# A change to a kernel

A Trainium2 kernel in raw Bass. Each change is traced through the code before it is run; then its result is given, and at the end why.

## The inputs

The reference program's inputs, by name, type and shape:

~~~text
L0_attn_hidden_states: float32 [4, 1024, 256]
L0_attn_w_q: float32 [64, 256]
L0_attn_w_k: float32 [64, 256]
L0_attn_w_v: float32 [64, 256]
L0_attn_w_o: float32 [256, 64]
L0_attn_gate: float32 [1]
L0_attn_memory: float32 [64, 64]
L0_attn_memory_norm: float32 [64]
L0_ffn_gate_w: float32 [2, 256]
L0_ffn_w1: float32 [2, 256, 1024]
L0_ffn_b1: float32 [2, 1024]
L0_ffn_w2: float32 [2, 1024, 256]
L0_ffn_b2: float32 [2, 256]
L0_ffn_sw1: float32 [256, 1024]
L0_ffn_sb1: float32 [1024]
L0_ffn_sw2: float32 [1024, 256]
L0_ffn_sb2: float32 [256]
L0_c: float32 [4, 256]
L0_wmod: float32 [256, 1536]
L1_attn_W_qkv: float32 [256, 768]
L1_attn_b_qkv: float32 [768]
L1_attn_W_out: float32 [256, 256]
L1_attn_b_out: float32 [256]
L1_ffn_router_w: float32 [256, 16]
L1_ffn_router_b: float32 [16]
L1_ffn_w_gate: float32 [16, 256, 352]
L1_ffn_w_up: float32 [16, 256, 352]
L1_ffn_w_down: float32 [16, 352, 256]
L1_ffn_sw_gate: float32 [256, 352]
L1_ffn_sw_up: float32 [256, 352]
L1_ffn_sw_down: float32 [352, 256]
L1_c: float32 [4, 256]
L1_wmod: float32 [256, 1536]
~~~

## The kernel

This version passes the check below. Parts that the changes do not touch are left out, as marked.

~~~python
from contextlib import ExitStack
import concourse.bass as bass
from concourse import mybir
F32 = mybir.dt.float32
F32R = mybir.dt.float32r
BF16 = mybir.dt.bfloat16
U32 = mybir.dt.uint32
ALU = mybir.AluOpType
ACT = mybir.ActivationFunctionType
AX = mybir.AxisListType
P = 128
B, S, D = 4, 1024, 256
# ... lines 13 to 15 left out
NT = B * NC
# ... lines 17 to 21 left out
WIN, STEP = 64, 32
# ... lines 23 to 26 left out
SLOTS = E1 * CAP
# ... lines 28 to 31 left out
NSLOT = SLOTS // P
# ... lines 33 to 95 left out
def mod_columns(pe, o, wm, scb, tiles):
    for i, jt in enumerate(tiles):
# ... lines 98 to 101 left out
def mod_rows(pe, Y, wm, scb, j, m):
    for b in range(B):
        for t_ in range(T2):
            ins = pe.matmul(Y[0:m, b // 2, (b % 2) * D:(b % 2 + 1) * D], scb[:, b, t_:t_ + 1].to_broadcast([P, m]),
# ... lines 106 to 127 left out
        ins = v.bn_stats(ln.st[:, b, :], x[:, b, c, 0:D])
# ... lines 129 to 131 left out
        ins = v.bn_aggr(ln.mv[:, b, :], ln.st[:, b, :])
# ... lines 133 to 149 left out
        ins = v.tensor_scalar(xn[:, b, :], x[:, b, c, 0:D], ln.mv[:, b, 0:1], ln.y[:, b:b + 1], ALU.subtract, ALU.mult)
# ... lines 151 to 159 left out
def modulate(act, dst, X, mod, scale, shift):
    for b in range(B):
        for t in range(T2):
            ins = act.activation(dst[:, t, b * P:(b + 1) * P], X[:, t, b * P:(b + 1) * P], ACT.Identity,
                                 bias=mod[:, shift, t, b:b + 1], scale=mod[:, scale, t, b:b + 1])
# ... lines 165 to 169 left out
def layer0(nc, sb, sem, a, k, X, Y, dram):
    with ExitStack() as s:
# ... lines 172 to 202 left out
        place, down_place = t("place", [P, NT]), t("down_place", [P, NT])
# ... lines 204 to 234 left out
        for e in range(3):
# ... lines 236 to 240 left out
            for g in range(T2):
                hs = slice(g * HT0 // 2, (g + 1) * HT0 // 2)
# ... lines 243 to 254 left out
        G = Steps("mhalf ident0 ident causal0 causalf tri0 tri trib causal zerob onesb ipos place")
# ... lines 256 to 258 left out
        an, av, ap, aa, at = sems("norma_vec", "attn_vec", "norma_pool", "attn_act", "attn_pe")
# ... lines 260 to 270 left out
        FA = Steps([n for i in range(HT0) for n in (f"relu{i}", f"hi{i}")])
# ... lines 272 to 282 left out
        bs = [slice(b * P, (b + 1) * P) for b in range(B)]
        aug = [slice(b * (DM + 1), (b + 1) * (DM + 1)) for b in range(B)]
        dm = [slice(b * DM, (b + 1) * DM) for b in range(B)]
# ... lines 286 to 293 left out
        def _(sp):
# ... lines 295 to 309 left out
            sp.wait_ge(at, AT(NC - 1, "state"))
# ... lines 311 to 329 left out
        def _(pool):
# ... lines 331 to 368 left out
            pool.tensor_copy(place[:], ipos[:]).then_inc(sp_, 1)
# ... lines 370 to 394 left out
        def _(act):
# ... lines 396 to 398 left out
            def xn_a(c):
                act.wait_ge(an, AN(c, "nb"))
                reach(act, at, AT(c - 1, "v"))
                for b in range(B):
                    ins = act.activation(xa[:, b], x[:, b, c, 0:D], ACT.Identity, bias=lna.nb[:, b:b + 1], scale=lna.y[:, b:b + 1])
                ins.then_inc(aa, 1)
            def h_a(c):
                act.wait_ge(at, AT(c, "xT"))
                modulate(act, hT, X, mod, 1, 0).then_inc(aa, 1)
            def sigma_a(c):
                act.wait_ge(at, AT(c, "qk"))
                reach(act, at, AT(c - 1, "state"))
                act.activation(ex[:], X[:, 3], ACT.Relu, scale=-1.0).then_inc(aa, 1)
                act.activation(sg[:], X[:, 3], ACT.Relu).then_inc(aa, 1)
                act.wait_ge(aa, AA(c, "neg"))
                act.activation(ex[:], ex[:], ACT.Exp, scale=-1.0).then_inc(aa, 1)
            def v_a(c):
                act.wait_ge(at, AT(c, "v"))
                act.wait_ge(sv, SV(0, "vones"))
                reach(act, at, AT(c - 1, "state"))
# ... lines 419 to 425 left out
            def xn_b(c):
# ... lines 427 to 429 left out
                for b in range(B):
                    ins = act.activation(hB[:, b], x[:, b, c, 0:D], ACT.Identity, bias=lnb.nb[:, b:b + 1], scale=lnb.y[:, b:b + 1])
# ... lines 432 to 469 left out
            act.activation(gv[:, 0:1], gcol[:], ACT.Exp, scale=-1.0).then_inc(sa, 1)
# ... lines 471 to 530 left out
        def _(v):
# ... lines 532 to 554 left out
            def scores(c):
                v.wait_ge(at, AT(c, "scores"))
                reach(v, at, AT(c - 1, "state"))
                if c == 0:
                    v.wait_ge(sp_, G(0, "causal"))
                v.tensor_tensor(amask, X[:, 3].rearrange("p (b q) -> p b q", b=B), causal.unsqueeze(1).to_broadcast([P, B, P]), ALU.mult).then_inc(av, 1)
                v.wait_ge(at, AT(c, "kT"))
                v.tensor_copy(ktok, X[:, 2, B * DM:2 * B * DM].rearrange("p (b d) -> p b d", b=B)).then_inc(av, 1)
            def combine(c):
                v.wait_ge(at, AT(c, "state"))
# ... lines 565 to 579 left out
                v.tensor_tensor(memn[:], mem[:, :, 0:DM], rd[:, 0, :].unsqueeze(2).to_broadcast([P, B, DM]), ALU.mult).then_inc(av, 1)
                reach(v, bt, BT(c - 1, "combT"))
                v.tensor_tensor(comb[:], loc[:, :, 0:DM], rd[:, 1, :].unsqueeze(2).to_broadcast([P, B, DM]), ALU.mult).then_inc(av, 1)
# ... lines 583 to 631 left out
            def low_b(c):
                for t_ in range(T2):
                    v.wait_ge(ba, BA(c, f"hi{t_}"))
                    v.tensor_tensor(hS[:, 1, t_], X[:, t_], hS[:, 0, t_].bitcast(F32), ALU.subtract).then_inc(bv, 1)
            def slot_b(c):
                j = slice(B * c, B * c + B)
# ... lines 638 to 640 left out
                v.tensor_tensor(slotf[:], place[:, j], X[:, 3, RANK:RANK + B], ALU.subtract).then_inc(sv_slot, 1)
# ... lines 642 to 644 left out
                if c == NC - 1:
# ... lines 646 to 648 left out
                    v.tensor_tensor(zslot[:], place[:, 0:1], n0f[:], ALU.add).then_inc(endv, 1)
                    v.wait_ge(av, AV(c, "comb"))
                    v.memset(zrow, 0.0).then_inc(endv, 1)
            def lo(c, i):
                v.wait_ge(fa, FA(c, f"hi{i}"))
# ... lines 654 to 690 left out
            v.tensor_tensor(wog[:], garow, woT.unsqueeze(1).to_broadcast([DM, B, D]), ALU.mult).then_inc(sv, 1)
            v.wait_ge(sp_, G(0, "place"))
            v.tensor_scalar(down_place[:], place[:], -1.0, float(S0 - 1), ALU.mult, ALU.add).then_inc(sv, 1)
            for c in TURNS:
                for i in range(HT0):
                    if isF(c if i else c - 1):
                        lo(c if i else c - 1, (i - 1) % HT0)
# ... lines 698 to 738 left out
            lo(NC - 1, HT0 - 1)
# ... lines 740 to 780 left out
        def _(pe):
            def turn_a(c):
# ... lines 783 to 789 left out
                ins.then_inc(at, 1)
            def qk_a(c):
# ... lines 792 to 798 left out
                ins.then_inc(at, 1)
            def v_a(c):
# ... lines 801 to 807 left out
                ins.then_inc(at, 1)
            def scores_a(c):
# ... lines 810 to 812 left out
                ins.then_inc(at, 1)
# ... lines 814 to 816 left out
                ins.then_inc(at, 1)
            def values_a(c):
# ... lines 819 to 825 left out
                ins.then_inc(at, 1)
# ... lines 827 to 829 left out
                ins.then_inc(at, 1)
# ... lines 831 to 833 left out
                ins.then_inc(at, 1)
# ... lines 835 to 863 left out
            def up(c, i):
# ... lines 865 to 873 left out
                cols = slice(i * P, (i + 1) * P)
# ... lines 875 to 916 left out
            for c in TURNS:
                for i in range(HT0):
# ... lines 919 to 947 left out
                    if c == NC - 2 and i == 5:
                        pe.wait_ge(low_w, NW)
                        pe.wait_ge(ba, BA(NC - 1, "combT"))
                        for o in range(2):
                            for h in range(HT0):
                                for j in range(2):
                                    ins = pe.matmul(X[:, 2, o * D:(o + 1) * D], rb1[:, o, h:h + 1].to_broadcast([P, P]), rw2[:, o, h, j].bitcast(F32),
# ... lines 955 to 1022 left out
def layer1_attention(nc, sb, sem, a, k, w, X, Y, dram, shared):
    with ExitStack() as s:
# ... lines 1025 to 1059 left out
        WV = Steps("lo hm par0 par1 gahalf gaabs ga wog bog gbhalf gbabs gb")
        WA, WT_ = Steps("hi sb cb"), Steps("ga gb sb cb")
# ... lines 1062 to 1065 left out
        PV, PA = Steps("even scores max sub sum recip prob pair0 pair1 pairsT attT"), Steps("exp diag")
        OV, OA, OT = Steps("zT z x"), Steps("zpairs"), Steps("z out")
        FV = Steps(LN_VEC + "scale h logits top topi kept".split())
# ... lines 1069 to 1085 left out
        def _(sp):
# ... lines 1087 to 1109 left out
            for b in range(B):
                sp.dma_start(dram["tokens"][b * S:(b + 1) * S, D:2 * D].rearrange("(c p) d -> p c d", p=P),
                             k["gbrow"][:, b:b + 1].to_broadcast([P, NC, D])).then_inc(gates_out, 16)
# ... lines 1113 to 1167 left out
        def _(act):
            def norm(c):
                act.wait_ge(nt, NT_(c, "xT"))
                for b in range(B):
                    for t_ in range(T2):
                        ins = act.activation(hT[:, t_, b, bass.ds(c * P, P)], Y[:, t_, b * P:(b + 1) * P], ACT.Identity,
                                             bias=mod[:, 0, t_, b:b + 1], scale=mod[:, 1, t_, b:b + 1])
# ... lines 1175 to 1185 left out
            def pairs(c):
                act.wait_ge(st, ST(c, "scores"))
                reach(act, pv, PV(c - 1, "scores"))
                for q in range(4):
                    part = slice(32 * q, 32 * q + 32)
                    ins = act.copy(raw[part], X[part].rearrange("p b (r n) -> p (b r) n", n=P)[:, :, part])
# ... lines 1192 to 1198 left out
            def exp(c):
                act.wait_ge(pv, PV(c, "sub"))
                act.activation(ex[:], sc[:], ACT.Exp, scale=HD ** -0.5).then_inc(pa, 1)
# ... lines 1202 to 1244 left out
        def _(v):
# ... lines 1246 to 1260 left out
            v.wait_ge(wa, WA(0, "hi"))
            v.tensor_tensor(w["qkvl"][:], qkv[:], w["qkvh"][:].bitcast(F32), ALU.subtract).then_inc(wv, 1)
            v.wait_ge(na, NA(1, "h"))
            def window(c):
                for i, first in ((0, STEP), (1, 0)):
                    v.wait_ge(sa, SA(c, f"win{i}"))
                    cols = slice(i * WIN, (i + 1) * WIN)
                    hi, lo = (win[:, j, :, :, cols].rearrange("p t b n -> p (t b) n") for j in range(2))
                    v.tensor_tensor(lo, hT[:].rearrange("p t b n -> p (t b) n")[:, :, bass.ds(c * WIN + first, WIN)],
                                    hi.bitcast(F32), ALU.subtract).then_inc(sv, 1)
            def projections(c):
                v.wait_ge(st, ST(c, "qk"))
                v.tensor_tensor(qk[:], X[:], w["bqk"][:].unsqueeze(1).to_broadcast([P, B, 2 * D]), ALU.add).then_inc(sv, 1)
            def less_max(c):
# ... lines 1275 to 1281 left out
                v.tensor_tensor(sc[:], sc[:], mx[:].unsqueeze(2).to_broadcast([P, R, HD]), ALU.subtract).then_inc(pv, 1)
            def softmax(c):
                v.wait_ge(pa, PA(c, "exp"))
                v.reduce_sum(sm[:], ex[:], AX.X).then_inc(pv, 1)
                v.wait_ge(pv, PV(c, "sum"))
                v.reciprocal(sm[:], sm[:]).then_inc(pv, 1)
                v.wait_ge(pv, PV(c, "recip"))
                v.tensor_tensor(ex[:], ex[:], sm[:].unsqueeze(2).to_broadcast([P, R, HD]), ALU.mult).then_inc(pv, 1)
# ... lines 1290 to 1311 left out
            def normed(c):
                norm_vector(v, lnf, fv, FV, c, x, xnf, fp, FP(c, "pow"), fv, FV(c - 1, "scale"))
            def modulated(c):
# ... lines 1315 to 1317 left out
                v.wait_ge(fv, FV(c, "scale"))
                v.tensor_tensor(h[:], h[:], w["sb"][:], ALU.add).then_inc(fv, 1)
            def logits(c):
                v.wait_ge(ft, FT_(c, "logits"))
                reach(v, fv, FV(c - 1, "kept"))
                v.tensor_tensor(lg[:], Y[:, 2, 0:B * E1].rearrange("p (b e) -> p b e", b=B),
                                w["rb"][:].unsqueeze(1).to_broadcast([P, B, E1]), ALU.add).then_inc(fv, 1)
# ... lines 1325 to 1348 left out
            for g in range(T2):
                ins = v.tensor_tensor(w["wog"][:, :, g, :], garow[:], wout[:, g:g + 1, :].to_broadcast([P, B, D]), ALU.mult)
            ins.then_inc(wv, 1)
            v.tensor_tensor(w["bog"][:], garow[:], bout[:].unsqueeze(1).to_broadcast([P, B, D]), ALU.mult).then_inc(wv, 1)
# ... lines 1353 to 1386 left out
        def _(pe):
            bs = [slice(b * P, (b + 1) * P) for b in range(B)]
# ... lines 1389 to 1410 left out
            def scores(c):
                pe.wait_ge(sv, SV(c, "qk"))
                for b in range(B):
                    for wi in range(2):
                        part = slice(WIN * (1 - wi), WIN * (2 - wi))
                        for g in range(T2):
                            r = 2 * (b % 2) + g
                            ins = pe.matmul(X[:, 2 * wi + b // 2, r * P:(r + 1) * P], qk[part, b, g * P:(g + 1) * P],
                                            qk[part, b, D + g * P:D + (g + 1) * P], start=True, stop=True)
                ins.then_inc(st, 1)
            def values(c):
                pe.wait_ge(sa, SA(c, "pairs"))
                for g in range(T2):
                    for t_ in range(T2):
                        cols = slice(2 * D + g * P, 2 * D + (g + 1) * P)
# ... lines 1426 to 1490 left out
class Unit:
    def __init__(self, u):
        self.u, self.pair, self.q, self.r = u, u // 2, u % 2, u % NBUF
    def next(self):
        return Unit(self.u + 1)
    def last(self):
        return Unit(self.u - 1)
class Swiglu:
    PRE_A, PRE_V, PRE_T = ["hin0", "hin1"], ["hin0", "hin1"], ["turn0", "turn1"]
    MAIN_A = [f"{n}{f}" for f in range(3) for n in ("silu", "hi")]
    MAIN_V = [f"{n}{f}" for f in range(3) for n in ("mul", "lo")]
# ... lines 1502 to 1516 left out
    def run(self, turn, first, end):
        first(Unit(0))
        for u in range(self.units):
            turn(Unit(u), u + 1 < self.units, u > 0)
        end(Unit(self.units - 1))
# ... lines 1522 to 1530 left out
    def gate_up(self, pe, un, f, wg, wu):
# ... lines 1532 to 1534 left out
        for base, wt, name in ((0, wg, "gate"), (2, wu, "up")):
# ... lines 1536 to 1544 left out
            for hf, (n0, n) in enumerate(self.halves):
# ... lines 1546 to 1549 left out
    def down(self, pe, un, wd):
        pe.wait_ge(self.main_v, self.MV(un.u, "lo2"))
        for j in range(self.tiles):
# ... lines 1553 to 1556 left out
            for f, (_, m) in enumerate(FT):
                rows = slice(j * P, (j + 1) * P)
# ... lines 1559 to 1570 left out
        return ap.rearrange("p (h n) -> p h n", h=len(self.halves))
    def silu(self, act, un, f, between=lambda: None):
        m = FT[f][1]
        act.wait_ge(self.main_t, self.MT(un.u, f"gate{f}"))
        reach(act, self.main_v, self.MV(un.u - 1, f"mul{f}"))
        act.activation(self.split(self.sil[0:m, f, :]), self.psum(0, m), ACT.Silu).then_inc(self.main_a, 1)
        between()
        act.wait_ge(self.main_v, self.MV(un.u, f"mul{f}"))
        reach(act, self.down_t, self.DN(un.u - 2, f"tile{self.tiles - 1}"))
        act.copy(self.acth[0:m, un.q, f, :], self.act[0:m, f, :]).then_inc(self.main_a, 1)
    def take_down(self, act, un, scale=None, free=None):
        for j in range(self.tiles):
            act.wait_ge(self.down_t, self.DN(un.u, f"tile{j}"))
            if j == 0 and free is not None:
                reach(act, *free)
            if scale is None:
                ins = act.copy(self.out[:, un.q, j, :], self.Y[:, 2 + j % 2, 0:D])
            else:
                ins = act.mul(self.out[:, un.q, j, :], self.Y[:, 2 + j % 2, 0:D], scale[:, j:j + 1])
            ins.then_inc(self.down_a, 1)
    def hin_lo(self, v, un, t):
        v.wait_ge(self.pre_a, self.PA(un.u, f"hin{t}"))
        n = self.tiles * P
        v.tensor_tensor(self.hin[:, un.q, 1, t, :], self.Y[:, 0:2].rearrange("p a n -> p (a n)")[:, 0:n],
                        self.hin[:, un.q, 0, t, :].bitcast(F32), ALU.subtract).then_inc(self.pre_v, 1)
    def mul(self, v, un, f, between=lambda: None):
        m = FT[f][1]
        v.wait_ge(self.main_t, self.MT(un.u, f"up{f}"))
        v.wait_ge(self.main_a, self.MA(un.u, f"silu{f}"))
        v.tensor_tensor(self.split(self.act[0:m, f, :]), self.psum(2, m), self.split(self.sil[0:m, f, :]), ALU.mult).then_inc(self.main_v, 1)
        between()
        v.wait_ge(self.main_a, self.MA(un.u, f"hi{f}"))
        v.tensor_tensor(self.actl[0:m, un.q, f, :], self.act[0:m, f, :], self.acth[0:m, un.q, f, :].bitcast(F32),
                        ALU.subtract).then_inc(self.main_v, 1)
def expert_inputs(sb, sem, s, k):
    near = sb("ew_rows", [P, 2, CAP // P, HROW], F32, s)
    far = k["x"][:].rearrange("p b c d -> p (b c d)")[:, 0:2 * (CAP // P) * HROW].rearrange("p (r j w) -> p r j w", r=2, w=HROW)
    return {
        "raw": sb("ew_raw", [P, 2, 2, T2, F1], F32, s), "rawd": sb("ew_rawd", [P, 2, 3, D], F32, s),
        "rows": [near[:, 0], near[:, 1], far[:, 0], far[:, 1]],
        "from": sb("ew_from", [P, NSLOT], U32, s), "to": sb("ew_to", [P, NSLOT], U32, s),
        "sums": sb("shared_sums", [P, 2, 4, D], F32, s), "stored": [sem(f"sw_stored{q}", s) for q in range(2)],
        "weights_in": [sem(f"ew_weights{q}", s) for q in range(2)], "rows_in": [sem(f"ew_rows{r}", s) for r in range(NBUF)],
    }
def load_expert_weights(sp, a, pre, un):
    q = un.q
    wd = a["L1_ffn_w_down"][un.u]
    for dst, src in (
        (pre["raw"][:, q, 0], a["L1_ffn_w_gate"][un.u].rearrange("(t p) n -> p t n", p=P)),
        (pre["raw"][:, q, 1], a["L1_ffn_w_up"][un.u].rearrange("(t p) n -> p t n", p=P)),
        (pre["rawd"][:, q, 0:2], wd[0:2 * P].rearrange("(t p) n -> p t n", p=P)),
        (pre["rawd"][0:F1 - 2 * P, q, 2], wd[2 * P:F1]),
    ):
        sp.dma_start(dst, src).then_inc(pre["weights_in"][q], 16)
def gather_expert_rows(pool, dram, pre, un):
    for j in range(CAP // P):
        n = un.u * (CAP // P) + j
        pool.indirect_dma_start(pre["rows"][un.r][:, j, :], None, dram["tokens"], bass.IndirectOffsetOnAxis(pre["from"][:, n:n + 1], 0),
                                bounds_check=B * S - 1, oob_is_err=False).then_inc(pre["rows_in"][un.r], 16)
def shared_and_routing(nc, sb, sem, a, k, X, Y, dram, shared, pre):
    with ExitStack() as s:
        t = lambda n, shape, dt=F32: sb(n, shape, dt, s)
        x = k["x"]
        sw = Swiglu(nc, sb, sem, s, "shared", X, Y, k["ident"], 4, [(0, 4 * P)], 2 * B, pre["sums"])
        raw, rawd, loads = shared["raw"], shared["rawd"], shared["loads"]
        wg = (t("sw_gh", [P, T2, F1], F32R), t("sw_gl", [P, T2, F1], F32R))
        wu = (t("sw_uh", [P, T2, F1], F32R), t("sw_ul", [P, T2, F1], F32R))
        wd = (t("sw_dh", [P, 3, D], F32R), t("sw_dl", [P, 3, D], F32R))
        rows = t("sw_rows", [P, 2, 4, D])
        NK = 2
        tri, onesb = t("tri", [P, P], BF16), t("onesb", [P, P], BF16)
        trif = t("trif", [P, P])
        ie, ief, lane = t("ie", [P, P], U32), t("ief", [P, E1]), t("lane", [P, P], BF16)
        pn, pnf, tn, tnf = t("pn", [P, 1], U32), t("pnf", [P, 1]), t("tn", [P, NT], U32), t("tnf", [P, NT])
        ti = t("ti", [P, NK, NT])
        one_hot, prod = t("one_hot", [P, NK, NT, E1]), t("prod", [P, NK, NT, E1])
        lg, ex = prod[:, 0], t("ex", [P, NT, E1])
        cnt = t("cnt", [P, NT * E1], BF16)
        keep, tot, incl = t("keep", [P, E1, NT]), t("tot", [P, E1, NT]), t("incl", [P, E1, NT])
        before = t("before", [P, NT, E1])
# ... lines 1651 to 1659 stand in the diff
        BS = Steps("gated whole")
        MX, tail = Steps("gated whole"), sem("sw_mixed_last", s)
        wts_a, wts_v, rt_v, rt_a, rt_t, rt_p = (sem(n, s) for n in ("sw_split_act", "sw_split_vec", "slots_vec", "slots_act", "slots_pe", "slots_pool"))
# ... lines 1663 to 1669 stand in the diff
        block = s.enter_context(nc.Block())
        half = lambda un: x[:, un.pair, 4 * un.q:4 * un.q + 4, :]
        lgt = k["logits"][:].rearrange("p b c e -> p (b c) e")
        top = k["top"][:].rearrange("p b c e -> p (b c) e")
        topi = k["topi"][:].rearrange("p b c e -> p (b c) e")
        @block.sync
        def _(sp):
            def load(un):
                reach(sp, base, BS(un.u - 2, "whole"))
                sp.dma_start(rows[:, un.q], dram["tokens"][un.u * 4 * P:(un.u + 1) * 4 * P, 0:D].rearrange("(j p) d -> p j d", p=P)).then_inc(rows_in[un.q], 16)
            def first(un):
                load(un)
                load(un.next())
                for q in range(2):
                    load_expert_weights(sp, a, pre, Unit(q))
            def turn(un, after, before_):
                if un.u + 2 < 2 * B:
                    load(Unit(un.u + 2))
                if before_:
                    store(un.last())
            def store_last(un):
                sp.wait_ge(tail, 2 * 4)
                send(un)
            def store(un):
                sp.wait_ge(mixed, MX(un.u, "whole"))
                send(un)
            def send(un):
                sp.dma_start(dram["out"][un.u * 4 * P:(un.u + 1) * 4 * P].rearrange("(j p) d -> p j d", p=P), sw.out[:, un.q]).then_inc(stored[un.q], 16)
            sw.eng = sp
            sw.run(turn, first, store_last)
        @block.gpsimd
        def _(pool):
            pool.memset(trif[:], 1.0).then_inc(rt_p, 1)
            pool.wait_ge(rt_p, RP(0, "tri0"))
            pool.affine_select(out=trif[:], in_=trif[:], compare_op=ALU.is_ge, fill=0.0, base=-1,
                               pattern=[[1, P]], channel_multiplier=-1).then_inc(rt_p, 1)
            pool.iota(ie[:], pattern=[[1, P]], base=0, channel_multiplier=0).then_inc(rt_p, 1)
            pool.iota(pn[:], pattern=[[0, 1]], base=1, channel_multiplier=1).then_inc(rt_p, 1)
            pool.iota(tn[:], pattern=[[P, NT]], base=0, channel_multiplier=0).then_inc(rt_p, 1)
            def keep_base(un):
                pool.wait_ge(sw.pre_t, sw.PT(un.u, "turn1"))
# ... lines 1711 to 1724 stand in the diff
            for i, (dst, src) in enumerate(((wg[0][:], raw[:, 0]), (wu[0][:], raw[:, 1]), (wd[0][:, 0:2], rawd[:, 0:2]),
                                            (wd[0][0:F1 - 2 * P, 2], rawd[0:F1 - 2 * P, 2]))):
                act.copy(dst, src).then_inc(wts_a, 1)
            def first(un):
                for t_ in range(T2):
                    sw.hin_hi(act, un, t_)
                act.wait_ge(rt_v, RV(0, "gap"))
                act.activation(ex[:], lg[:], ACT.Exp).then_inc(rt_a, 1)
                act.activation(e2[:], e2[:], ACT.Exp).then_inc(rt_a, 1)
                act.wait_ge(rt_p, RP(0, "tri"))
                act.copy(tri[:], trif[:]).then_inc(rt_a, 1)
                act.activation(onesb[:], trif[:], ACT.Identity, bias=1.0, scale=0.0).then_inc(rt_a, 1)
            def turn(un, after, before_):
                sw.silu(act, un, 0)
                if after:
                    sw.hin_hi(act, un.next(), 0)
                if before_:
                    down(un.last())
                if un.u == 2:
                    act.wait_ge(rt_v, RV(0, "v0"))
                    act.dma_start(dram["tokens"][:, 2 * D:HROW].rearrange("(t p) w -> p t w", p=P), picks[:]).then_inc(picks_out, 16)
                sw.silu(act, un, 1)
                if after:
                    sw.hin_hi(act, un.next(), 1)
                sw.silu(act, un, 2)
            def down(un):
                sw.take_down(act, un, free=(stored[un.q], 16 * un.pair))
            sw.eng = act
            sw.run(turn, first, down)
        def did(ins):
            ins.then_inc(rt_v, 1)
        def route_pairs(v):
            bc = lambda ap: ap.unsqueeze(2).to_broadcast([P, NT, E1])
            v.wait_ge(rt_p, RP(0, "tn"))
            did(v.tensor_copy(lane[:], ie[:]))
            did(v.tensor_copy(pnf[:], pn[:]))
            did(v.tensor_copy(tnf[:], tn[:]))
            did(v.tensor_tensor(lg[:], lgt, top[:, :, 0:1].to_broadcast([P, NT, E1]), ALU.subtract))
            did(v.tensor_tensor(e2[:], top[:, :, 1], top[:, :, 0], ALU.subtract))
            did(v.tensor_copy(ti[:], topi[:, :, 0:NK].rearrange("p t k -> p k t")))
            v.tensor_copy(ief[:], ie[:, 0:E1])
            did(v.tensor_copy(picks[:, :, 2:4], topi[:, :, 0:NK]))
            v.wait_ge(rt_v, RV(0, "picked"))
            v.drain()
            for kk in range(NK):
                did(v.tensor_tensor(one_hot[:, kk], ief[:].unsqueeze(1).to_broadcast([P, NT, E1]), bc(ti[:, kk]), ALU.is_equal))
            v.wait_ge(rt_v, RV(0, "oh1"))
            did(v.tensor_tensor(cnt[:].rearrange("p (t e) -> p t e", e=E1), one_hot[:, 0], one_hot[:, 1], ALU.add))
            did(v.memset(keep[:], 1.0))
            v.wait_ge(rt_v, RV(0, "keep1"))
            did(v.memset(keep[:, :, 0:1], 0.0))
        def route_tiles_before(v):
            v.wait_ge(rt_t, RT(0, "count"))
            did(v.tensor_copy(tot[:], Y[:, 3, 0:NT * E1].rearrange("p (t e) -> p e t", e=E1)))
            v.wait_ge(rt_v, RV(0, "tot"))
            flat = lambda ap: ap.rearrange("p e t -> p (e t)")
            did(v.tensor_tensor_scan(flat(incl[:]), flat(keep[:]), flat(tot[:]), 0.0, ALU.mult, ALU.add))
            v.wait_ge(rt_v, RV(0, "scan"))
            did(v.tensor_tensor(incl[:], incl[:], tot[:], ALU.subtract))
            v.wait_ge(rt_v, RV(0, "excl"))
            did(v.tensor_tensor(before[:], Y[:, 2, 0:NT * E1].rearrange("p (t e) -> p t e", e=E1), incl[:].rearrange("p e t -> p t e"), ALU.add))
            v.wait_ge(rt_v, RV(0, "before"))
        def route_places(v):
            for kk in range(NK):
                if kk == 0:
                    v.wait_ge(rt_a, RA(0, "exp"))
                ins = v.tensor_tensor(prod[:, kk], one_hot[:, kk], before[:], ALU.mult)
            did(ins)
            v.wait_ge(rt_v, RV(0, "prod"))
            did(v.reduce_sum(pos[:].rearrange("p k t -> p (k t)"), prod[:].rearrange("p k t e -> p (k t) e"), AX.X))
            v.wait_ge(rt_v, RV(0, "pos"))
            did(v.tensor_scalar(tile[:], pos[:], float(P), None, ALU.is_ge))
            for n in range(2, CAP // P):
                v.wait_ge(rt_v, RV(0, f"t{n - 1}"))
                did(v.scalar_tensor_tensor(out=tile[:], in0=pos[:], scalar=float(n * P), in1=tile[:], op0=ALU.is_ge, op1=ALU.add))
            v.wait_ge(rt_v, RV(0, "t4"))
            did(v.scalar_tensor_tensor(out=lof[:], in0=tile[:], scalar=-float(P), in1=pos[:], op0=ALU.mult, op1=ALU.add))
            did(v.scalar_tensor_tensor(out=hif[:], in0=ti[:], scalar=float(CAP // P), in1=tile[:], op0=ALU.mult, op1=ALU.add))
            did(v.tensor_scalar(over[:], pos[:], float(CAP), float(4 * SLOTS), ALU.is_ge, ALU.mult))
            v.wait_ge(rt_v, RV(0, "over"))
            did(v.tensor_tensor(hif[:], hif[:], over[:], ALU.add))
        def route_weights(v):
            v.wait_ge(rt_a, RA(0, "e2"))
            did(v.reduce_sum(z[:], ex[:], AX.X))
            v.wait_ge(rt_v, RV(0, "z"))
            did(v.reciprocal(z[:], z[:]))
            v.wait_ge(rt_v, RV(0, "rz"))
            did(v.tensor_tensor(e2[:], e2[:], z[:], ALU.mult))
            v.wait_ge(rt_v, RV(0, "p2"))
            did(v.scalar_tensor_tensor(out=val[:], in0=z[:], scalar=1e-9, in1=e2[:], op0=ALU.add, op1=ALU.add))
            v.wait_ge(rt_v, RV(0, "sum"))
            did(v.reciprocal(val[:], val[:]))
            v.wait_ge(rt_v, RV(0, "rs"))
# ... lines 1818 to 1835 stand in the diff
            v.wait_ge(rt_v, RV(0, "ids0"))
            did(v.tensor_tensor(ids[:], X[:, 1, NSLOT:2 * NSLOT], ids[:], ALU.add))
            v.wait_ge(rt_v, RV(0, "ids"))
            did(v.tensor_scalar(pre["from"][:], ids[:], -1.0, 0.0, ALU.add, ALU.max))
            did(v.tensor_scalar(empty[:], ids[:], 0.0, float(4 * SLOTS), ALU.is_equal, ALU.mult))
            v.wait_ge(rt_v, RV(0, "empty"))
            did(v.scalar_tensor_tensor(out=pre["to"][:], in0=ids[:], scalar=-1.0, in1=empty[:], op0=ALU.add, op1=ALU.add))
        @block.vector
        def _(v):
            for i, (lo, src, hi) in enumerate(((wg[1][:], raw[:, 0], wg[0][:]), (wu[1][:], raw[:, 1], wu[0][:]),
                                               (wd[1][:, 0:2], rawd[:, 0:2], wd[0][:, 0:2]),
                                               (wd[1][0:F1 - 2 * P, 2], rawd[0:F1 - 2 * P, 2], wd[0][0:F1 - 2 * P, 2]))):
                v.wait_ge(wts_a, i + 1)
                v.tensor_tensor(lo, src, hi.bitcast(F32), ALU.subtract).then_inc(wts_v, 1)
            def first(un):
                for t_ in range(T2):
                    sw.hin_lo(v, un, t_)
                route_pairs(v)
            def turn(un, after, before_):
                at = un.u
                sw.mul(v, un, 0)
                if after:
                    sw.hin_lo(v, un.next(), 0)
                if at == 0:
# ... lines 1860 to 1878 stand in the diff
                v.wait_ge(sw.down_a, sw.DN(un.u, "tile3"))
                v.tensor_tensor(o, o, k["gbrow"][:, un.pair:un.pair + 1, :].to_broadcast([P, 4, D]), ALU.mult).then_inc(mixed, 1)
                v.wait_ge(base, BS(un.u, "whole"))
                v.wait_ge(mixed, MX(un.u, "gated"))
                v.tensor_tensor(o, o, half(un), ALU.add).then_inc(mixed, 1)
            def mix_tiles(un):
                v.wait_ge(base, BS(un.u, "whole"))
                for j in range(4):
                    o = sw.out[:, un.q, j]
                    v.wait_ge(sw.down_a, sw.DN(un.u, f"tile{j}"))
                    v.tensor_tensor(o, o, k["gbrow"][:, un.pair, :], ALU.mult).then_inc(tail, 1)
                    v.wait_ge(tail, 2 * j + 1)
                    v.tensor_tensor(o, o, half(un)[:, j], ALU.add).then_inc(tail, 1)
            sw.eng = v
            sw.run(turn, first, mix_tiles)
        @block.tensor
        def _(pe):
            def counts():
                pe.wait_ge(rt_v, RV(0, "cnt"))
                pe.wait_ge(rt_a, RA(0, "ones"))
                pe.matmul(Y[:, 2], tri[:], cnt[:], start=True, stop=True)
                pe.matmul(Y[:, 3], onesb[:], cnt[:], start=True, stop=True).then_inc(rt_t, 1)
            def place(g):
                pe.wait_ge(rt_v, RV(0, f"grp{g}"))
                for i in range(GRP):
                    ins = pe.matmul(X[:, 1, 0:2 * NSLOT], at_lane[:, g % 2, i], at_tile[:, g % 2, i].rearrange("p a n -> p (a n)"),
                                    start=g == 0 and i == 0, stop=g == NGRP - 1 and i == GRP - 1)
                ins.then_inc(rt_t, 1)
            def turn_in(un, t_):
                pe.wait_ge(rows_in[un.q], 16 * (un.pair + 1))
                sw.turn_in(pe, un, t_, rows[:, un.q])
            def first(un):
                for t_ in range(T2):
                    turn_in(un, t_)
                pe.wait_ge(wts_v, 4)
            def turn(un, after, before_):
                sw.gate_up(pe, un, 0, wg, wu)
                if after:
                    turn_in(un.next(), 0)
                if before_:
# ... lines 1919 to 1933 stand in the diff
def experts(nc, sb, sem, a, k, X, Y, dram, pre):
    with ExitStack() as s:
        t = lambda n, shape, dt=F32: sb(n, shape, dt, s)
        NTE = CAP // P
        sw = Swiglu(nc, sb, sem, s, "expert", X, Y, k["ident"], NTE, [(0, CAP // 2), (CAP // 2, CAP // 2)], E1)
        raw, rawd, rows, weights_in, rows_in = (pre[n] for n in ("raw", "rawd", "rows", "weights_in", "rows_in"))
        wgu = [t(f"ew_{n}", [P, 2, 2, T2, F1], F32R) for n in ("h", "l")]
        wdn = [t(f"ew_d{n}", [P, 2, 3, D], F32R) for n in ("h", "l")]
        chosen, wt = t("ew_chosen", [P, NTE, 2]), t("ew_weight", [P, 2, NTE])
        added = [sem(f"ew_added{q}", s) for q in range(2)]
        high, split = sem("ew_high", s), sem("ew_split", s)
        weighed, gated = (sem(f"ew_{n}", s) for n in ("weighed", "gated"))
        HI, SPL, WE = Steps("gu d01 d2"), Steps("gul d01l d2l"), Steps("chosen weight")
        arrived = lambda un: 16 * NTE * (un.u // NBUF + 1)
        M2 = F1 - 2 * P
        block = s.enter_context(nc.Block())
        @block.sync
        def _(sp):
            def load(un):
                if un.u < 2:
                    return
                reach(sp, split, SPL(un.u - 2, "d2l"))
                load_expert_weights(sp, a, pre, un)
            def turn(un, after, before):
                if after:
                    load(un.next())
            sw.eng = sp
            sw.run(turn, load, lambda un: None)
        @block.gpsimd
        def _(pool):
            def add(un, tilewise=False):
                reach(pool, added[1 - un.q], 16 * NTE * (un.pair + un.q))
                if not tilewise:
                    pool.wait_ge(gated, un.u + 1)
                for j in range(NTE):
                    if tilewise:
                        pool.wait_ge(gated, un.u + 1 + j)
                    n = un.u * NTE + j
                    pool.indirect_dma_start(dram["out"], bass.IndirectOffsetOnAxis(pre["to"][:, n:n + 1], 0), sw.out[:, un.q, j, :], None,
                                            compute_op=ALU.add,
                                            bounds_check=B * S - 1, oob_is_err=False).then_inc(added[un.q], 16)
            def gather(un):
                reach(pool, gated, un.u - NBUF + 1)
                gather_expert_rows(pool, dram, pre, un)
            def first(un):
                for q in range(2):
                    pool.wait_ge(pre["stored"][q], 16 * B)
            def turn(un, after, before):
                if un.u + 2 < E1:
                    gather(Unit(un.u + 2))
                if before:
                    add(un.last())
            sw.eng = pool
            sw.run(turn, first, lambda un: add(un, True))
            for q in range(2):
                pool.wait_ge(added[q], 16 * NTE * E1 // 2)
        @block.scalar
        def _(act):
            def split(un):
                act.wait_ge(weights_in[un.q], 64 * (un.pair + 1))
                reach(act, sw.main_t, sw.MT(un.u - 2, "up2"))
                act.copy(wgu[0][:, un.q], raw[:, un.q]).then_inc(high, 1)
            def split_out(un):
                reach(act, sw.down_t, sw.DN(un.u - 2, f"tile{NTE - 1}"))
                act.copy(wdn[0][:, un.q, 0:2], rawd[:, un.q, 0:2]).then_inc(high, 1)
                act.copy(wdn[0][0:M2, un.q, 2], rawd[0:M2, un.q, 2]).then_inc(high, 1)
            def first(un):
                sw.hin_hi(act, un, 0)
                split(un)
                sw.hin_hi(act, un, 1)
                split_out(un)
            def turn(un, after, before):
                sw.silu(act, un, 0)
                if after:
                    sw.hin_hi(act, un.next(), 0)
                if before:
                    down(un.last())
                if after:
                    split(un.next())
                sw.silu(act, un, 1)
# ... lines 2014 to 2023 left out
        def _(v):
            def weights(un):
                v.wait_ge(rows_in[un.r], arrived(un))
                reach(v, weighed, WE(un.u - 1, "weight"))
                v.scalar_tensor_tensor(out=chosen[:], in0=rows[un.r][:, :, 2 * D + 2:HROW], scalar=float(un.u), in1=rows[un.r][:, :, 2 * D:2 * D + 2],
                                       op0=ALU.is_equal, op1=ALU.mult).then_inc(weighed, 1)
# ... lines 2030 to 2102 left out
def kernel(**inputs):
    import numpy as np
    import concourse.bacc as bacc
    from concourse.bass_utils import run_bass_kernel_spmd
# ... lines 2107 to 2116 left out
~~~

## The check

Each version is built for the chip and then run in the instruction-level simulator with its race detector on. The run must end, and the outputs must be finite and agree with the reference within bounds. A version can fail by a data race, a semaphore race, a deadlock, NaN or inf, wrong values, a read of memory that it has not written, or a refusal by the build. The simulator fills memory that was never written with NaN and refuses most reads of bytes that still belong to an earlier tile. The race detector takes semaphore waits and drains, with what follows from them, as order. Queue order serves between TensorE's matmuls and transposes, except in the row-tile case below; on another engine it does not order a compute instruction's write after an earlier compute instruction's read, whatever the distance. It also counts as data races, when nothing orders them, two engines on one PSUM bank and 32-partition quadrant, reads included; two matmuls from different row tiles of one tiling mode into one bank and quadrant; and two Pool instructions in which different Q7 cores both read or both write the same 16 partitions, the cores being counted from each operand's start partition. A wait on an engine's compute instruction covers its earlier compute instructions. Most reads of SBUF or PSUM bytes last written under another tensor's name are refused, padding included.

## Change 1, to the kernel above

~~~diff
--- before.py
+++ after.py
@@ -1651,9 +1651,11 @@
         z, e2, val, pos = t("z", [P, NT]), t("e2", [P, NT]), t("val", [P, NT]), t("pos", [P, NK, NT])
         tile, over, lof, hif = (t(n, [P, NK, NT]) for n in ("tile", "over", "lof", "hif"))
         picks = t("picks", [P, NT, 4])
+        marks = [[], [0], [1], [2, 3], [4], [5, 6], [7], []]
         GRP, NGRP = 8, NK * NT // 8
         at_lane = t("at_lane", [P, 2, GRP, P], BF16)
         at_tile = t("at_tile", [P, 2, GRP, 2, NSLOT], BF16)
+        hit = tot[:].rearrange("p e t -> p (e t)").bitcast(BF16)[:, 0:GRP * NSLOT].rearrange("p (i n) -> p i n", i=GRP)
         ids, empty = t("ids", [P, NSLOT]), t("empty", [P, NSLOT])
         rows_in = [sem(f"sw_rows{q}", s) for q in range(2)]
         mixed, base = sem("sw_mixed", s), sem("sw_base", s)
@@ -1663,7 +1665,7 @@
         picks_out = sem("picks_stored", s)
         stored = pre["stored"]
         RV = Steps("lane pn tn sub gap ti picked oh0 oh1 cnt keep1 keep0 tot scan excl before prod pos t1 t2 t3 t4 lof hi0 over hi "
-                   "z rz p2 sum rs v1 v0 " + " ".join(f"grp{g}" for g in range(8)) + " ids0 ids from empty to")
+                   "z rz p2 sum rs v1 v0 " + " ".join(f"hit{g} lanes{g} part{g} grp{g}" for g in range(8)) + " ids0 ids from empty to")
         RA = Steps("exp e2 tri ones")
         RT = Steps("count " + " ".join(f"grp{g}" for g in range(8)))
         RP = Steps("tri0 tri ie pn tn")
@@ -1711,14 +1713,12 @@
                 pool.tensor_tensor(rows[:, un.q], rows[:, un.q], k["gbrow"][:, un.pair:un.pair + 1, :].to_broadcast([P, 4, D]), ALU.mult).then_inc(base, 1)
                 pool.wait_ge(base, BS(un.u, "gated"))
                 pool.tensor_tensor(half(un), half(un), rows[:, un.q], ALU.add).then_inc(base, 1)
-            for u in range(6):
+            for u in range(2 * B):
                 keep_base(Unit(u))
             pool.wait_ge(rt_v, RV(0, "from"))
             pool.wait_ge(picks_out, 16)
             gather_expert_rows(pool, dram, pre, Unit(0))
-            keep_base(Unit(6))
             gather_expert_rows(pool, dram, pre, Unit(1))
-            keep_base(Unit(7))
         @block.scalar
         def _(act):
             act.wait_ge(loads, 16 * 4)
@@ -1818,18 +1818,21 @@
             did(v.tensor_tensor(picks[:, :, 1], val[:], e2[:], ALU.mult))
             did(v.tensor_tensor(picks[:, :, 0], val[:], z[:], ALU.mult))
         def group(g):
-            return [(g // 4, (g % 4) * GRP + i) for i in range(GRP)]
+            return g // 4, slice((g % 4) * GRP, (g % 4 + 1) * GRP)
         def mark(v, g):
-            q = g % 2
-            v.wait_ge(rt_v, RV(0, "hi"))
+            kk, tts = group(g)
+            rows_of = lambda ap, n: ap[:, kk, tts].unsqueeze(2).to_broadcast([P, GRP, n])
+            lanes = lambda n: lane[:, 0:n].unsqueeze(1).to_broadcast([P, GRP, n])
+            v.wait_ge(rt_v, RV(0, "hi") if g == 0 else RV(0, f"grp{g - 1}"))
+            did(v.tensor_tensor(hit, lanes(NSLOT), rows_of(hif, NSLOT), ALU.is_equal))
             if g >= 2:
                 v.wait_ge(rt_t, RT(0, f"grp{g - 2}"))
-            for i, (kk, tt) in enumerate(group(g)):
-                lo, hi = lof[:, kk, tt:tt + 1], hif[:, kk, tt:tt + 1]
-                v.tensor_scalar(at_lane[:, q, i], lane[:], lo, None, ALU.is_equal)
-                v.tensor_scalar(at_tile[:, q, i, 0], lane[:, 0:NSLOT], hi, pnf[:, 0:1], ALU.is_equal, ALU.mult)
-                ins = v.tensor_scalar(at_tile[:, q, i, 1], lane[:, 0:NSLOT], hi, tnf[:, tt:tt + 1], ALU.is_equal, ALU.mult)
-            did(ins)
+            did(v.tensor_tensor(at_lane[:, g % 2], lanes(P), rows_of(lof, P), ALU.is_equal))
+        def scale(v, g):
+            kk, tts = group(g)
+            v.wait_ge(rt_v, RV(0, f"hit{g}"))
+            did(v.tensor_tensor(at_tile[:, g % 2, :, 1], hit, tnf[:, tts].unsqueeze(2).to_broadcast([P, GRP, NSLOT]), ALU.mult))
+            did(v.tensor_scalar(at_tile[:, g % 2, :, 0], hit, pnf[:, 0:1], None, ALU.mult))
         def slot_tokens(v):
             v.wait_ge(rt_t, RT(0, f"grp{NGRP - 1}"))
             did(v.tensor_copy(ids[:], X[:, 1, 0:NSLOT]))
@@ -1860,19 +1863,21 @@
                     route_tiles_before(v)
                 if at == 1:
                     route_weights(v)
-                if 1 <= at <= 4:
-                    mark(v, 2 * at - 2)
-                if at == 5:
-                    slot_tokens(v)
+                for g in marks[at]:
+                    mark(v, g)
+                    if g != marks[at][-1]:
+                        scale(v, g)
                 if before_:
                     mix(un.last())
+                if at == 2 * B - 1:
+                    slot_tokens(v)
                 sw.mul(v, un, 1)
                 if at == 0:
                     route_places(v)
-                if 1 <= at <= 4:
-                    mark(v, 2 * at - 1)
                 if after:
                     sw.hin_lo(v, un.next(), 1)
+                if marks[at]:
+                    scale(v, marks[at][-1])
                 sw.mul(v, un, 2)
             def mix(un):
                 o = sw.out[:, un.q]
@@ -1919,15 +1924,13 @@
                     if un.u == 1:
                         pe.wait_ge(rt_v, RV(0, "before"))
                     sw.down(pe, un.last(), wd)
-                    if 2 <= un.u <= 5:
-                        place(2 * un.u - 3)
+                    for g in marks[un.u - 1][-1:] + marks[un.u][:-1]:
+                        place(g)
                 else:
                     counts()
                 sw.gate_up(pe, un, 1, wg, wu)
                 if after:
                     turn_in(un.next(), 1)
-                if 1 <= un.u <= 4:
-                    place(2 * un.u - 2)
                 sw.gate_up(pe, un, 2, wg, wu)
             sw.eng = pe
             sw.run(turn, first, lambda un: sw.down(pe, un, wd))
~~~

### Trace

1. Hunks in diff order, without judgement.
   - Hunk 1 adds `marks`, a list of groups per turn, and `hit`, a BF16 view of `tot`.
   - Hunk 2 gives `RV` four steps per group (`hit`, `lanes`, `part`, `grp`) where there was one. The semaphore is `rt_v`.
   - Hunk 3 makes Pool run all eight `keep_base` calls before its waits on `from` and `picks_out` and before both gathers. It touches `rows`, `x`, `base` and `rows_in`.
   - Hunk 4 makes `group` return an index and a slice, and splits `mark` into `mark` (`hit`, `at_lane`) and `scale` (`at_tile`), built from group-wide `tensor_tensor` calls.
   - Hunk 5 reorders the Vector turn: marks by table, last `scale` late, `slot_tokens` moved from turn 5 to turn 7.
   - Hunk 6 moves every `place` to just after `sw.down`. It touches `X[:, 1]` and `rt_t`.

2. Sizes. `NT` is 32, since the routing tiles cover 4096 tokens of 128 each, so `NGRP` = 2·32/8 = 8. The wait on `t4` together with `range(2, CAP // P)` gives `CAP // P` = 5, so `NSLOT` = 5·E1. `tot` holds 32·E1 fp32 values, which is 64·E1 BF16 values. `hit` takes 8·5·E1 = 40·E1, so it fits for any E1. No new SBUF is allocated.

3. Does `hit` read foreign or unwritten bytes? It is a view of the tensor `tot`, so the name is the same. Each group rewrites all of `hit` before `scale` reads it, and `scale` waits on `hit{g}`. One point stays open: `.bitcast(BF16)` from fp32 changes the element size, while the printed bitcasts only change between 4-byte types. The operand is contiguous and the slice suits a doubled last dimension. The builder code is not printed, so this carries a small residue.

4. Does the first `hit` overwrite `tot` while it is still needed? The readers of `tot` are the scan and `incl - tot`, which increments `excl`. Group 0 waits on `RV(0, "hi")`, a later step than `excl`. A wait on a Vector instruction covers its earlier ones. No later line reads `tot` as counts. The hazard closes at that wait.

5. Step counts. The order in code per group is `hit`, `lanes` in `mark`, then the two `did` calls in `scale`, which become `part` and `grp`. Is any group's `mark` issued before the previous group's `scale`?
   - Turn 3: mark 2, scale 2, mark 3, then scale 3 late in the turn.
   - Turn 5: mark 5, scale 5, mark 6, scale 6 late.
   - Turns 1, 2, 4 and 6 each have one mark and one late scale.
   
   No other `did` falls between a mark and its late scale. `route_weights` runs before mark 0 in turn 1, and `slot_tokens` waits for turn 7. Increments match the list `... v1 v0 hit0 lanes0 part0 grp0 ... grp7 ids0 ...`.

6. Reuse of `hit`. `mark(g)` waits on `grp{g-1}`, the last step of the previous scale, so both earlier reads of `hit` have finished. At g = 3 the wait is on `grp2`, issued just before on the same queue, so it is met.

7. Reuse of `at_lane` and `at_tile`, two slots by `g % 2`. `mark(g)` waits for `RT(0, grp{g-2})` before it writes `at_lane`. `scale(g)` has no such wait of its own, but it follows `mark(g)` on the Vector queue, so the same wait stands in front of it. On the read side, `place(g)` waits for `grp{g}`, which covers `lanes` and `part`. Ordered both ways.

8. Does PE place groups in order? The loop is `marks[un.u - 1][-1:] + marks[un.u][:-1]`.
   - u = 1: none. u = 2: 0. u = 3: 1, 2. u = 4: 3.
   - u = 5: 4, 5. u = 6: 6. u = 7: 7.
   
   All eight appear once and in order. `start` belongs to group 0 and `stop` to group 7, and `rt_t` counts agree with `RT`.

9. Can Vector and PE wait on each other inside turn 3? Vector finishes `mul` 0 and `hin_lo`, then mark 2 waits for `RT` grp0, placed at PE turn 2. Scale 2 follows. Mark 3 waits for grp1, which PE gives in turn 3 after `down(2)`.
   - `down(2)` needs `lo2` of unit 2, finished in Vector turn 2.
   - Its evacuation by ScalarE needs `hi0` of turn 3 (`mul0` is done), `hin_hi`, and `stored[0]` at 16. That is store 0, gated by mix 0 from Vector turn 1.
   - `place(1)` needs `grp1`, done at the end of Vector turn 2.
   
   Nothing there needs mark 3. `place(2)` needs `grp2`, issued before mark 3. The circle does not form.

10. Turn 5 has the same shape. Mark 5 waits for grp3 (PE turn 4). Mark 6 waits for grp4 (PE turn 5, after `down(4)`), which needs `grp4` from Vector turn 4 and `stored[0]` at 32, from store 2 after mix 2 in Vector turn 3. `place(5)` needs scale 5, issued before mark 6. In turn 6, mark 7 waits for grp5, PE turn 5. All are satisfiable.

11. Turn 7: `mix(6)` then `slot_tokens`, then `mul` 1. PE gives `place(7)` after `down(6)` and before its gate/up 1, and `grp7` comes from the late scale of Vector turn 6. `mix(6)` waits `BS(6, "whole")`. With the old Pool order that would come after the wait on `from`, and `from` now comes after `mix(6)`, a circle. Hunk 3 moves `keep_base` 6 and 7 ahead, and those wait only for `turn1` and `base`. `from` then follows in turn 7, and `mix_tiles(7)` finds `base` complete.

12. The sync queue: `load(un)` waits for `BS(un - 2, "whole")`, and Pool no longer stops in the middle, so the loads come no later. The picks DMA still waits `v0` in ScalarE turn 2, given in Vector turn 1.

13. Do the gathers hit live memory? Units 0 and 1 go to `near`, not the part aliased to `x`. They wait on `from` and `picks_out`. They read `dram["tokens"]` after its last printed write. `to` is still produced in the Vector stream before the block ends.

14. PSUM. `X[:, 1]` now stays live to turn 7. The one half is 512 columns, with bases 0 and 2 for gate and up, so the running matmuls use `X[:, 0]` and `X[:, 2]` as far as the printed lines show. The body of `psum` is not printed. The copy to `ids` waits on the last `rt_t` and the next block follows after the add. PE's neighbouring gate/up 1 goes to other banks, so the Trainium skill's bank × quadrant collision does not arise.

15. Operand legality and values. The shapes are [P, 8, NSLOT] and [P, 8, P] on every operand, with broadcasts of step 0. Both inputs start at partition 0, so the different-quadrant hang described in the Trainium skill cannot occur. Inputs mix BF16 and fp32, and Vector computes in fp32, so the comparison is unchanged. `pnf` runs 1 to 128 and `tnf` holds multiples of 128 up to 3968 (31·128), all exact in BF16. `hit` is 0 or 1. `at_tile[..., 0]` still carries `pnf` and `[..., 1]` still `tnf`, and the slice `(g % 4) * GRP` picks the same tiles as before. The gathered numbers are the same.

16. Weighing. The riskiest new access is `hit`, written over `tot` and reused per group. It is closed by the waits on `hi` and on `grp{g-1}`. The likeliest hang, at marks 3 and 6, is closed by `scale` being issued before the next mark and by PE's order 0 to 7. The residue is the size-changing bitcast and the unprinted helper bodies. The forecast is a pass.

Verdict before the run: it passes the check (chance of passing: 86 in 100).

### Result

The version passed the check.

## Why change 1 passed

A near version deadlocked:

~~~text
DeadlockException: Deadlock detected!
simulate(): machine quiescent with 17 timeline(s) still parked — deadlock:
  Core 0: DVE waits for PL, PL waits for DVE.
  The program has branches, so an instruction said to be still to come may never run.
  Core 0: DVE is stuck at I-11624 (EventSemaphore, just before kernel.py:1890): sw_base (Sem208) is 12 and must be >= 14. PL I-11040 (TensorTensor, kernel.py:1713) would add 1, but comes 11 instructions after I-11023, where PL is stuck; 3 more instructions would add to it.
[cut]
~~~

From that version to this one:

~~~diff
--- before.py
+++ after.py
@@ -1714,12 +1714,10 @@
                 pool.wait_ge(base, BS(un.u, "gated"))
                 pool.tensor_tensor(half(un), half(un), rows[:, un.q], ALU.add).then_inc(base, 1)
-            for u in range(6):
+            for u in range(2 * B):
                 keep_base(Unit(u))
             pool.wait_ge(rt_v, RV(0, "from"))
             pool.wait_ge(picks_out, 16)
             gather_expert_rows(pool, dram, pre, Unit(0))
-            keep_base(Unit(6))
             gather_expert_rows(pool, dram, pre, Unit(1))
-            keep_base(Unit(7))
         @block.scalar
         def _(act):
~~~

The place most easily broken is the order on the Pool queue. `slot_tokens(v)` now runs in Vector turn 7, after `mix(un.last())`, so `from` is signalled only after `mix` of unit 6. That mix executes `v.wait_ge(base, BS(un.u, "whole"))`, which for unit 6 is 2·6 + 2 = 14.

In the near version Pool ran `for u in range(6)`, giving 6·2 = 12, and then met `pool.wait_ge(rt_v, RV(0, "from"))` ahead of `keep_base(Unit(6))`. The message says exactly that: `sw_base (Sem208) is 12 and must be >= 14`, and I-11040, which would add 1, lies behind I-11023, where Pool is stuck. I-11023 is likely the wait on `from`; the message does not name it. Units 6 and 7 account for the four missing increments, 1 plus 3 more.

`for u in range(2 * B)` runs all eight units before that wait, so `base` reaches 16 without needing `from`. In the original kernel `if at == 5: slot_tokens(v)` gave `from` two turns earlier, before `mix` of unit 6, which protected the split Pool order. The deciding rule comes from the code and the message: an engine blocked on a wait reaches none of its later increments.

The trace in hindsight. The forecast was right. Step 11 decided it: it named the circle between `from` and `mix(6)` and the move of `keep_base` that opens it. Two phrases are false. In step 15 it is "on every operand": the operand `pnf[:, 0:1]` is a [P, 1] scalar; the other operands have the shapes given. In step 1 it is "built from group-wide `tensor_tensor` calls": three of the four calls are, but `scale` writes `at_tile[:, g % 2, :, 0]` with `v.tensor_scalar`. The counts recompute: 40·E1 against 64·E1 values, places 0 to 7 in order, `stored[0]` at 16 and 32. Steps 3 and 14 rested on unprinted code, the size-changing `.bitcast(BF16)` and the body of `psum`. The pass settles both doubts for the build and simulator; a run on the chip is not run.

To carry over. When a producer such as `slot_tokens` is moved later on one engine, check every wait that now precedes it there, and whether the engine that waits for its result still owes increments to those waits.
